# A change to a kernel

A Trainium2 kernel in Tile for eight cores. Each change is traced through the code before it is run; then its result is given, and at the end why.

## The inputs

From the reference program:

~~~python
kernel_name = 'mk_recurrent_d1_jaxref_r8_7eb575'
~~~

The reference program's inputs, by name, type and shape, before any split over the cores:

~~~text
L0_attn_x: bfloat16 [32, 256, 128]
L0_attn_W_q: bfloat16 [128, 128]
L0_attn_b_q: bfloat16 [128]
L0_attn_W_k: bfloat16 [128, 128]
L0_attn_b_k: bfloat16 [128]
L0_attn_W_v: bfloat16 [128, 128]
L0_attn_b_v: bfloat16 [128]
L0_attn_W_o: bfloat16 [128, 128]
L0_attn_b_o: bfloat16 [128]
L0_attn_rel_k_table: bfloat16 [5, 8]
L0_attn_rel_v_table: bfloat16 [5, 8]
L0_ffn_gate_w: bfloat16 [128, 8]
L0_ffn_gate_b: bfloat16 [8]
L0_ffn_w1: bfloat16 [8, 128, 512]
L0_ffn_b1: bfloat16 [8, 512]
L0_ffn_w2: bfloat16 [8, 512, 128]
L0_ffn_b2: bfloat16 [8, 128]
~~~

## The kernel

This version passes the check below.

~~~python
import math
import concourse.bass as bass
import concourse.tile as tile
from concourse import mybir
from concourse.libnrt import PhysicalAddress, get_dma_mask_from_physical, logical_to_physical_core_id
BF = mybir.dt.bfloat16
F32 = mybir.dt.float32
I32 = mybir.dt.int32
U32 = mybir.dt.uint32
ALU = mybir.AluOpType
ACT = mybir.ActivationFunctionType
AX = mybir.AxisListType
B, S, E, H, D = 4, 256, 128, 16, 8
NT = 8
FF, NE = 512, 8
NBLK = 23
NSLOT = NBLK * 128
ROW = 130
WROW = 1028
NEG = -30000.0
SC = 1.0 / math.sqrt(8.0)
def input_shard_spec():
    return {"L0_attn_x": (("core_a", "core_b", "hbm"), None, None)}
def kernel(tc, ins, outs):
    nc = tc.nc
    out = outs[0]
    x = ins["L0_attn_x"]
    V, A, G, T, SY = nc.vector, nc.scalar, nc.gpsimd, nc.tensor, nc.sync
    with (
        tc.sbuf_pool(name="const", bufs=1) as cp,
        tc.sbuf_pool(name="work", bufs=1) as wp,
        tc.sbuf_pool(name="rot", bufs=2) as rp,
        tc.sbuf_pool(name="hid", bufs=6) as hr,
        tc.psum_pool(name="psum", bufs=8) as pp,
        tc.tile_pool(name="dram", bufs=1, space=bass.MemoryType.DRAM) as dp,
    ):
        PS = lambda shape, dt=F32: pp.tile(shape, dt, name="ps")
        sp_order = tc.manual_schedule(engines={mybir.EngineType.SP})
        sp_order.__enter__()
        xt = wp.tile([128, NT, 128], BF, name="xt")
        xv = x[:, :, :].rearrange("b (n p) e -> p (b n) e", p=128)
        SY.dma_start(xt[:, 0:4, :], xv[:, 0:4, :])
        A.dma_start(xt[:, 4:8, :], xv[:, 4:8, :])
        wq = cp.tile([128, 128], BF, name="wq")
        wk = cp.tile([128, 128], BF, name="wk")
        wv = cp.tile([128, 128], BF, name="wv")
        wo = cp.tile([128, 128], BF, name="wo")
        gw = cp.tile([128, NE], BF, name="gw")
        rows = cp.tile([2, 128], BF, name="rows")
        relkT = cp.tile([8, 5], BF, name="relkT")
        relv = cp.tile([128, 5, 8], BF, name="relv")
        bvb = cp.tile([128, 128], BF, name="bvb")
        gbb = cp.tile([128, NE], BF, name="gbb")
        bob = cp.tile([128, 128], BF, name="bob")
        b2 = cp.tile([NE, 128], BF, name="b2")
        SY.dma_start(gw[:], ins["L0_ffn_gate_w"][:, :])
        A.dma_start(gbb[:], ins["L0_ffn_gate_b"][:].partition_broadcast(128))
        SY.dma_start(wq[:], ins["L0_attn_W_q"][:, :])
        A.dma_start(wk[:], ins["L0_attn_W_k"][:, :])
        SY.dma_start(rows[0:1, :], ins["L0_attn_b_q"][:].unsqueeze(0))
        SY.dma_start(rows[1:2, :], ins["L0_attn_b_k"][:].unsqueeze(0))
        SY.dma_start(relkT[:], ins["L0_attn_rel_k_table"][:, :].rearrange("r d -> d r"), allow_slow_non_contiguous=True)
        ident = cp.tile([128, 128], BF, name="ident")
        G.memset(ident[:], 1.0)
        G.affine_select(ident[:], ident[:], pattern=[[1, 128]], compare_op=ALU.is_equal, fill=0.0, base=0, channel_multiplier=-1)
        summ = cp.tile([128, 16], BF, name="summ")
        G.memset(summ[:], 1.0)
        G.affine_select(summ[:], summ[:], pattern=[[-8, 16]], compare_op=ALU.is_ge, fill=0.0, base=0, channel_multiplier=1)
        G.affine_select(summ[:], summ[:], pattern=[[8, 16]], compare_op=ALU.is_ge, fill=0.0, base=7, channel_multiplier=-1)
        seld = cp.tile([8, 16, 8], BF, name="seld")
        G.memset(seld[:], 1.0)
        G.affine_select(seld[:], seld[:], pattern=[[0, 16], [-1, 8]], compare_op=ALU.is_equal, fill=0.0, base=0, channel_multiplier=1)
        xg = dp.tile([NSLOT, ROW], BF, name="xg")
        yd = dp.tile([2048 + NSLOT, 128], BF, name="yd")
        gx = wp.tile([128, NBLK, ROW], BF, name="gx")
        wb = wp.tile([128, NBLK, WROW], BF, name="wb")
        wall = cp.tile([128, NE, WROW], BF, name="wall")
        fid = cp.tile([128, NBLK], I32, name="fid")
        G.iota(fid[:], pattern=[[1, NBLK]], base=2048, channel_multiplier=NBLK)
        G.memset(gx[:].bitcast(I32)[:, :, 0:64], 0)
        G.tensor_copy(gx[:].bitcast(I32)[:, :, 64], fid[:])
        ones = cp.tile([128, 128], BF, name="ones")
        V.memset(ones[:], 1.0)
        mean1 = cp.tile([128, 128], BF, name="mean1")
        V.memset(mean1[:], 1.0 / 128.0)
        CA = cp.tile([128, 1156], BF, name="CA")
        CB = cp.tile([128, 1156], BF, name="CB")
        cview = lambda a: (
            a[:, 0:512].rearrange("p (k c) -> p k c", c=128),
            a[:, 512:640],
            a[:, 640:772].rearrange("p (h c) -> p h c", c=33),
            a[:, 772:1156].rearrange("p (h c) -> p h c", c=96),
        )
        dview = lambda a: (
            a[:, 0:512].rearrange("p (j k) -> p j k", k=128),
            a[:, 512:1024].rearrange("p (j k) -> p j k", k=128),
            a[:, 1024:1156].rearrange("p (h c) -> p h c", c=33),
        )
        ek, bk, tm, bm = cview(CA[0:32, :])
        sd, sj, ts = dview(CB[0:32, :])
        V.memset(CA[0:32, 0:640], 1.0)
        V.memset(CA[0:32, 640:1156], 0.0)
        G.affine_select(ek, ek, pattern=[[-32, 4], [1, 128]], compare_op=ALU.is_equal, fill=0.0, base=0, channel_multiplier=-1)
        G.affine_select(tm, tm, pattern=[[0, 4], [-1, 33]], compare_op=ALU.is_ge, fill=NEG, base=-1, channel_multiplier=1)
        G.affine_select(bm, bm, pattern=[[0, 4], [-1, 96]], compare_op=ALU.is_ge, fill=NEG, base=-1, channel_multiplier=32)
        G.affine_select(bk, bk, pattern=[[1, 128]], compare_op=ALU.is_ge, fill=0.0, base=0, channel_multiplier=-32)
        G.affine_select(bk, bk, pattern=[[-1, 128]], compare_op=ALU.is_ge, fill=0.0, base=31, channel_multiplier=32)
        iota8i = cp.tile([128, 8], I32, name="iota8i")
        G.iota(iota8i[:], pattern=[[1, 8]], base=0, channel_multiplier=0)
        iota8 = cp.tile([128, 8], F32, name="iota8")
        G.tensor_copy(iota8[:], iota8i[:])
        thr = cp.tile([128, 8], F32, name="thr")
        G.tensor_scalar(thr[:], iota8[:], 128.0, None, ALU.mult)
        iotabi = cp.tile([1, NBLK], I32, name="iotabi")
        G.iota(iotabi[:], pattern=[[1, NBLK]], base=0, channel_multiplier=0)
        iotab = cp.tile([1, NBLK], F32, name="iotab")
        G.tensor_copy(iotab[:], iotabi[:])
        upper = cp.tile([128, 128], BF, name="upper")
        G.memset(upper[:], 1.0)
        G.affine_select(upper[:], upper[:], pattern=[[1, 128]], compare_op=ALU.is_gt, fill=0.0, base=0, channel_multiplier=-1)
        ltri = cp.tile([128, 8, 8], F32, name="ltri")
        G.memset(ltri[:], 1.0)
        G.affine_select(ltri[:], ltri[:], pattern=[[1, 8], [-1, 8]], compare_op=ALU.is_gt, fill=0.0, base=0, channel_multiplier=0)
        ids = cp.tile([128, NT, 2], I32, name="ids")
        G.iota(ids[:], pattern=[[128, NT], [1024, 2]], base=0, channel_multiplier=1)
        xr = wp.tile([128, NT, 2, ROW], BF, name="xr")
        G.tensor_copy(xr[:].bitcast(I32)[:, :, :, 64], ids[:])
        b1t = cp.tile([128, NE, 4], BF, name="b1t")
        SY.dma_start(xg[:, :].rearrange("(p j) w -> p j w", p=128), gx[:])
        SY.dma_start(wv[:], ins["L0_attn_W_v"][:, :])
        SY.dma_start(relv[:], ins["L0_attn_rel_v_table"][:, :].partition_broadcast(128))
        SY.dma_start(bvb[:], ins["L0_attn_b_v"][:].partition_broadcast(128))
        for r in range(1, 4):
            SY.dma_start(CA[32 * r : 32 * r + 32, :], CA[0:32, :])
        SY.dma_start(wall[:, :, 0:512], ins["L0_ffn_w1"][:, :, :].rearrange("e h f -> h e f"))
        SY.dma_start(b1t[:], ins["L0_ffn_b1"][:, :].rearrange("e (p c) -> p e c", c=4))
        SY.dma_start(wall[:, :, 512:1024], ins["L0_ffn_w2"][:, :, :].rearrange("e (p c) h -> p e (c h)", c=4))
        G.tensor_scalar(wall[:, :, 1024:1028], b1t[:], -1.0, None, ALU.mult)
        st = wp.tile([128, NT, 6], F32, name="st")
        mv = wp.tile([128, NT, 2], F32, name="mv")
        for n in range(NT):
            V.bn_stats(st[:, n, :], xt[:, n, :])
        for n in range(NT):
            V.bn_aggr(mv[:, n, :], st[:, n, :])
        rstd = wp.tile([128, NT], F32, name="rstd")
        nmr = wp.tile([128, NT], F32, name="nmr")
        ve = wp.tile([128, NT], F32, name="ve")
        half = cp.tile([128, NT], F32, name="half")
        V.memset(half[:], -0.5)
        V.tensor_scalar(ve[:], mv[:, :, 1], 1e-5, None, ALU.add)
        G.tensor_tensor(rstd[:], ve[:], half[:], ALU.pow)
        blk = cp.tile([32, 128], BF, name="blk")
        G.memset(blk[:], 1.0)
        G.affine_select(blk[:], blk[:], pattern=[[1, 128]], compare_op=ALU.is_ge, fill=0.0, base=96, channel_multiplier=-32)
        G.affine_select(blk[:], blk[:], pattern=[[-1, 128]], compare_op=ALU.is_ge, fill=0.0, base=-65, channel_multiplier=32)
        G.affine_select(blk[:], blk[:], pattern=[[1, 128]], compare_op=ALU.is_ge, fill=0.0, base=-32, channel_multiplier=0)
        G.memset(sj, 1.0)
        G.affine_select(sj, sj, pattern=[[-1, 4], [0, 128]], compare_op=ALU.is_equal, fill=0.0, base=0, channel_multiplier=1)
        G.memset(ts, 0.0)
        G.affine_select(ts, ts, pattern=[[0, 4], [1, 33]], compare_op=ALU.is_ge, fill=NEG, base=-2, channel_multiplier=-1)
        G.tensor_tensor(sd, sj, blk[:].unsqueeze(1).to_broadcast([32, 4, 128]), ALU.add)
        EK, BK, TM, BM = cview(CA[:])
        SD, SJ, TS = dview(CB[:])
        mng = wp.tile([128, NT, 4, 32], BF, name="mng")
        G.memset(mng[:], 0.0)
        G.affine_select(mng[:, :, :, 4:7], mng[:, :, :, 4:7], pattern=[[0, NT], [0, 4], [-32, 3]], compare_op=ALU.is_ge, fill=NEG, base=-32, channel_multiplier=1)
        for r in range(1, 4):
            SY.dma_start(CB[32 * r : 32 * r + 32, :], CB[0:32, :])
        SY.dma_start(wo[:], ins["L0_attn_W_o"][:, :])
        SY.dma_start(bob[:], ins["L0_attn_b_o"][:].partition_broadcast(128))
        SY.dma_start(b2[:], ins["L0_ffn_b2"][:, :])
        hm = cp.tile([128, 4], F32, name="hm")
        V.tensor_reduce(hm[:], summ[:].rearrange("p (r j) -> p j r", j=4), axis=AX.X, op=ALU.add)
        bps = PS([128, 2], BF)
        T.transpose(bps[:], rows[:], ident[0:2, 0:2])
        bT = cp.tile([128, 2], F32, name="bT")
        V.tensor_copy(bT[:], bps[:])
        bqs = cp.tile([128, 1], F32, name="bqs")
        V.tensor_scalar(bqs[:], bT[:, 0:1], SC, None, ALU.mult)
        rps = PS([128, 5])
        T.matmul(rps[:], seld[:].rearrange("a h d -> a (h d)"), relkT[:], start=True, stop=True)
        rk = cp.tile([128, 5], F32, name="rk")
        V.tensor_copy(rk[:], rps[:])
        rkd = cp.tile([128, 2], F32, name="rkd")
        V.tensor_scalar(rkd[:, 0:1], rk[:, 2:3], rk[:, 0:1], None, ALU.subtract)
        V.tensor_scalar(rkd[:, 1:2], rk[:, 1:2], rk[:, 0:1], None, ALU.subtract)
        xT = wp.tile([128, NT * 128], BF, name="xT")
        xnTp = wp.tile([128, 2 + NT * 128], BF, name="xnTp")
        V.memset(xnTp[:, 0:2], 0.0)
        xnT = xnTp[:, 2:]
        pst = PS([128, 1024], BF)
        for n in range(NT):
            T.transpose(pst[:, n * 128 : (n + 1) * 128], xt[:, n, :], ident[:])
        A.copy(xT[:], pst[:])
        xn = xr[:, :, 0, 0:128]
        V.scalar_tensor_tensor(nmr[:], mv[:, :, 0], -1.0, rstd[:], ALU.mult, ALU.mult)
        for n in range(NT):
            if n % 4 < 2:
                V.tensor_scalar(xn[:, n, :], xt[:, n, :], mv[:, n, 0:1], rstd[:, n : n + 1], ALU.subtract, ALU.mult)
            else:
                A.activation(xn[:, n, :], xt[:, n, :], ACT.Identity, bias=nmr[:, n : n + 1], scale=rstd[:, n : n + 1])
        for c in range(2):
            pst2 = PS([128, 512], BF)
            for n in range(4):
                T.transpose(pst2[:, n * 128 : (n + 1) * 128], xn[:, 4 * c + n, :], ident[:])
            V.tensor_copy(xnT[:, c * 512 : (c + 1) * 512], pst2[:])
        V.tensor_copy(xr[:, :, 1, 0:128], xn)
        gps = PS([128, 72])
        T.matmul(gps[:, 64:72], ones[:], gw[:], start=True, stop=True)
        for n in range(NT):
            T.matmul(gps[:, n * 8 : n * 8 + 8], xT[:, n * 128 : (n + 1) * 128], gw[:], start=True, stop=True)
        gsb = wp.tile([128, 72], F32, name="gsb")
        V.tensor_copy(gsb[:], gps[:])
        lg = wp.tile([128, NT, 8], F32, name="lg")
        mx8 = wp.tile([128, NT, 8], F32, name="mx8")
        gm = wp.tile([128, NT, 8], F32, name="gm")
        V.tensor_tensor(gm[:], gsb[:, 64:72].unsqueeze(1).to_broadcast([128, NT, 8]), mv[:, :, 0:1].to_broadcast([128, NT, 8]), ALU.mult)
        V.tensor_tensor(lg[:], gsb[:, 0:64].rearrange("p (n e) -> p n e", e=8), gm[:], ALU.subtract)
        V.tensor_tensor(lg[:], lg[:], rstd[:].unsqueeze(2).to_broadcast([128, NT, 8]), ALU.mult)
        V.tensor_tensor(lg[:], lg[:], gbb[:].unsqueeze(1).to_broadcast([128, NT, 8]), ALU.add)
        ix8 = wp.tile([128, NT, 8], U32, name="ix8")
        for n in range(NT):
            V.max(mx8[:, n, :], lg[:, n, :])
            V.max_index(ix8[:, n, :], mx8[:, n, :], lg[:, n, :])
        ixf = wp.tile([128, NT, 2], F32, name="ixf")
        V.tensor_copy(ixf[:], ix8[:, :, 0:2])
        oh = wp.tile([128, NT, 2, 8], F32, name="oh")
        V.tensor_tensor(oh[:], iota8[:].unsqueeze(1).unsqueeze(1).to_broadcast([128, NT, 2, 8]), ixf[:].unsqueeze(3).to_broadcast([128, NT, 2, 8]), ALU.is_equal)
        mskb = wp.tile([128, NT, 8], BF, name="mskb")
        V.tensor_tensor(mskb[:], oh[:, :, 0, :], oh[:, :, 1, :], ALU.add)
        rkp = PS([128, 9, 8])
        T.matmul(rkp[:, 0:8, :], upper[:], mskb[:], start=True, stop=False, skip_group_check=True)
        for n in range(NT):
            T.matmul(rkp[:, n + 1 : 9, :], ones[:], mskb[:, n : n + 1, :].to_broadcast([128, 8 - n, 8]), start=False, stop=True, skip_group_check=True)
        cmp = wp.tile([128, 8, 8], F32, name="cmp")
        nb = wp.tile([128, 8], F32, name="nb")
        V.tensor_tensor(cmp[:], rkp[:, 8, :].unsqueeze(2).to_broadcast([128, 8, 8]), thr[:].unsqueeze(1).to_broadcast([128, 8, 8]), ALU.is_gt)
        V.tensor_reduce(nb[:], cmp[:], axis=AX.X, op=ALU.add)
        cm2 = wp.tile([128, 8, 8], F32, name="cm2")
        bb = wp.tile([128, 8], F32, name="bb")
        V.tensor_tensor(cm2[:], nb[:].unsqueeze(1).to_broadcast([128, 8, 8]), ltri[:], ALU.mult)
        V.tensor_reduce(bb[:], cm2[:], axis=AX.X, op=ALU.add)
        pos = wp.tile([128, NT, 8], F32, name="pos")
        V.scalar_tensor_tensor(pos[:], bb[:].unsqueeze(1).to_broadcast([128, NT, 8]), 128.0, rkp[:, 0:8, :], ALU.mult, ALU.add)
        V.tensor_tensor(oh[:], oh[:], pos[:].unsqueeze(2).to_broadcast([128, NT, 2, 8]), ALU.mult)
        posk = wp.tile([128, NT, 2], F32, name="posk")
        V.tensor_reduce(posk[:], oh[:], axis=AX.X, op=ALU.add)
        slot = wp.tile([128, NT, 2], U32, name="slot")
        V.tensor_copy(slot[:], posk[:])
        bend = wp.tile([1, 8], F32, name="bend")
        V.tensor_tensor(bend[:], bb[0:1, :], nb[0:1, :], ALU.add)
        cm3 = wp.tile([1, NBLK, 8], F32, name="cm3")
        V.tensor_tensor(cm3[:], iotab[:].unsqueeze(2).to_broadcast([1, NBLK, 8]), bend[:].unsqueeze(1).to_broadcast([1, NBLK, 8]), ALU.is_ge)
        ebf = wp.tile([1, NBLK], F32, name="ebf")
        V.tensor_reduce(ebf[:], cm3[:], axis=AX.X, op=ALU.add)
        ebi = wp.tile([1, NBLK], I32, name="ebi")
        V.tensor_scalar(ebi[:], ebf[:], 7.0, None, ALU.min)
        for n in range(NT):
            for k in range(2):
                i_ = G.indirect_dma_start(out=xg[:, :], out_offset=bass.IndirectOffsetOnAxis(ap=slot[:, n, k : k + 1], axis=0), in_=xr[:, n, k, :], in_offset=None)
                tc.declare_no_dep(i_.ins, group="xg", reason="rows are distinct")
                tc.add_to_no_dep_group("xg", i_.ins)
        gxd = xg[:, :].rearrange("(j p) w -> p j w", p=128)
        GR = [(0, 4), (4, 8), (8, 16), (16, 23)]
        for j in range(NBLK):
            if j == 10:
                for a, b in GR:
                    SY.dma_start(gx[:, a:b, :], gxd[:, a:b, :])
            e = SY.value_load(ebi[0:1, j : j + 1], min_val=0, max_val=NE - 1)
            SY.dma_start(wb[:, j, :], wall[:, bass.ds(e, 1), :].rearrange("p a w -> p (a w)"))
        QT = wp.tile([128, 1024], BF, name="QT")
        KT = wp.tile([128, 1024], BF, name="KT")
        Qm = wp.tile([128, 4, 1024], BF, name="Qm")
        for c in range(2):
            sl = slice(c * 512, (c + 1) * 512)
            qp, kp = PS([128, 512]), PS([128, 512])
            T.matmul(qp[:], wq[:], xnT[:, sl], start=True, stop=True)
            T.matmul(kp[:], wk[:], xnT[:, sl], start=True, stop=True)
            A.activation(QT[:, sl], qp[:], ACT.Identity, bias=bqs[:], scale=SC)
            A.activation(KT[:, sl], kp[:], ACT.Identity, bias=bT[:, 1:2], scale=1.0)
            for j in range(4):
                V.tensor_scalar(Qm[:, j, sl], QT[:, sl], hm[:, j : j + 1], None, ALU.mult)
        prd = wp.tile([128, 2, 1024], BF, name="prd")
        bsc = wp.tile([128, NT, 2, 16], F32, name="bsc")
        bvr = cp.tile([128, 3, 128], BF, name="bvr")
        for i in range(3):
            G.tensor_tensor(
                bvr[:, i, :].rearrange("p (h d) -> p h d", d=8),
                bvb[:].rearrange("p (h d) -> p h d", d=8),
                relv[:, i, :].unsqueeze(1).to_broadcast([128, 16, 8]),
                ALU.add,
            )
        Vx = wp.tile([128, 3, NT, 16, 9], BF, name="Vx")
        V.memset(Vx[:, :, :, :, 8:9], 1.0)
        def values():
            for i in (2, 1, 0):
                for hf in range(2):
                    vp = PS([128, 4, 128])
                    T.matmul(vp[:], mean1[:], bvr[:, i : i + 1, :].to_broadcast([128, 4, 128]), start=True, stop=False, skip_group_check=True)
                    for n in range(4):
                        o = 2 + (4 * hf + n) * 128 - (1 if i == 1 else 0)
                        T.matmul(vp[:, n, :], xnTp[:, o : o + 128], wv[:], start=False, stop=True, skip_group_check=True)
                    A.copy(Vx[:, i, 4 * hf : 4 * hf + 4, :, 0:8], vp[:].rearrange("p n (h d) -> p n h d", d=8))
        def bands():
            V.memset(prd[:, 1, 0:1], 0.0)
            V.scalar_tensor_tensor(prd[:, 0, :], KT[:], rkd[:, 0:1], QT[:], ALU.add, ALU.mult)
            V.scalar_tensor_tensor(prd[:, 1, 1:1024], KT[:, 0:1023], rkd[:, 1:2], QT[:, 1:1024], ALU.add, ALU.mult)
            bnp = PS([128, NT, 2, 16])
            for n in range(NT):
                for i in range(2):
                    T.matmul(bnp[:, n, i, :], prd[:, i, n * 128 : (n + 1) * 128], summ[:], start=True, stop=True)
            V.tensor_copy(bsc[:], bnp[:])
            for n in range(0, NT, 2):
                V.memset(bsc[0:1, n, 1, :], NEG)
        mxr = wp.tile([128, NT, 16], F32, name="mxr")
        mT = wp.tile([128, 1024], BF, name="mT")
        bs2 = wp.tile([128, NT, 2, 16], F32, name="bs2")
        be = wp.tile([128, NT, 2, 16], BF, name="be")
        zz = wp.tile([128, 2, NT, 16, 9], BF, name="zz")
        RG = lambda r: slice(32 * r, 32 * r + 32)
        MORD = [(1, 0, 0), (1, 1, 0), (1, 2, 0), (1, 3, 0), (1, 0, 1), (1, 1, 1), (1, 2, 1), (1, 3, 1), (0, 0, 0), (0, 1, 0), (0, 2, 0), (0, 3, 0)]
        EORD = [(w, (r + 2) % 4, p) for w, r, p in MORD]
        def mtile(b, wide, r, jp):
            sp = PS([128, 512])
            rs, ops, c0 = RG(r), [], b * 256
            if wide:
                v, nh, j0, q0, w, d0 = sp[:].rearrange("p (j c) -> p j c", c=256), 2, 2 * jp, c0 + 128, 256, 128
            else:
                v, nh, j0, q0, w, d0 = sp[:].rearrange("p (j c) -> p j c", c=128), 4, 0, c0, 128, 0
            for jj in range(nh):
                ops.append((v[:, jj, :], Qm[rs, j0 + jj, q0 : q0 + 128], KT[rs, c0 : c0 + w]))
            ops.append((v[:, :, d0 + 32 : d0 + 128], BK[rs, :], BM[rs, 0:nh, :]))
            for kk in range(4):
                lo = 1 if (kk == 0 and not wide) else 0
                ops.append((v[:, :, d0 + 32 * kk - 1 + lo : d0 + 32 * kk + 32], EK[rs, kk, :], TM[rs, 0:nh, lo:33]))
            def fin():
                h0 = 4 * r + j0
                V.tensor_reduce(mxr[:, 2 * b + wide, h0 : h0 + nh], v, axis=AX.X, op=ALU.max)
            return ops, fin
        def etile(b, P0, P1, wide, r, jp):
            sp = PS([128, 512])
            rs, ops, c0 = RG(r), [], b * 256
            if wide:
                nh, j0 = 2, 2 * jp
                v = sp[:].rearrange("p (j c) -> p j c", c=256)
                for jj in range(2):
                    ops.append((v[:, jj, :], KT[rs, c0 : c0 + 128], Qm[rs, j0 + jj, c0 : c0 + 256]))
                for jj in range(2):
                    ops.append((v[:, jj, 0:128], SD[rs, j0 + jj, :], mT[rs, c0 : c0 + 128]))
                    ops.append((v[:, jj, 128:256], SJ[rs, j0 + jj, :], mT[rs, c0 + 128 : c0 + 256]))
            else:
                nh, j0 = 4, 0
                v = sp[:].rearrange("p (j c) -> p j c", c=128)
                for j in range(4):
                    ops.append((v[:, j, :], KT[rs, c0 + 128 : c0 + 256], Qm[rs, j, c0 + 128 : c0 + 256]))
                for j in range(4):
                    ops.append((v[:, j, :], SD[rs, j, :], mT[rs, c0 + 128 : c0 + 256]))
            for kk in range(4):
                w = 32 if (kk == 3 and not wide) else 33
                ops.append((v[:, :, 32 * kk : 32 * kk + w], EK[rs, kk, :], TS[rs, 0:nh, 0:w]))
            def fin():
                h0 = 4 * r + j0
                A.activation((P0 if wide else P1)[:, h0 : h0 + nh, :], v, ACT.Exp)
            return ops, fin
        def emit(tiles):
            lists = [t[0] for t in tiles]
            for i in range(max(len(l) for l in lists)):
                for l in lists:
                    if i < len(l):
                        o, lh, rh = l[i]
                        T.matmul(o, lh, rh, start=i == 0, stop=i == len(l) - 1, skip_group_check=True)
            for t in tiles:
                t[1]()
        def after_max(b):
            n0 = 2 * b
            for i in range(2):
                V.tensor_tensor(mxr[:, n0 : n0 + 2, :], mxr[:, n0 : n0 + 2, :], bsc[:, n0 : n0 + 2, i, :], ALU.max)
            v4 = lambda ap: ap.rearrange("p n (r j) -> p n r j", j=4)
            V.tensor_scalar(mng[:, n0 : n0 + 2, :, 0:4], v4(mxr[:, n0 : n0 + 2, :]), -1.0, None, ALU.mult)
            mps = PS([128, 256], BF)
            for k in range(2):
                T.transpose(mps[:, k * 128 : (k + 1) * 128], mng[:, n0 + k].rearrange("p r k -> p (r k)"), ident[:])
            A.copy(mT[:, b * 256 : (b + 1) * 256], mps[:])
            for i in range(2):
                V.tensor_tensor(v4(bs2[:, n0 : n0 + 2, i, :]), v4(bsc[:, n0 : n0 + 2, i, :]), mng[:, n0 : n0 + 2, :, 0:4], ALU.add)
            A.activation(be[:, n0 : n0 + 2], bs2[:, n0 : n0 + 2], ACT.Exp)
            for i, vi in ((0, 2), (1, 1)):
                for k in range(2):
                    (V if b == 0 else G).tensor_tensor(zz[:, i, n0 + k], Vx[:, vi, n0 + k], be[:, n0 + k, i, :].unsqueeze(2).to_broadcast([128, 16, 9]), ALU.mult)
        s = wp.tile([128, NT, 128], F32, name="s")
        rden = wp.tile([128, NT, 16], F32, name="rden")
        def pv(b, P0, P1):
            O = rp.tile([128, 2, 16, 8], BF, name="O")
            for qb in range(2):
                n = 2 * b + qb
                op = PS([128, 16, 9])
                for i in range(2):
                    T.matmul(op[:], ident[:], zz[:, i, n], start=i == 0, stop=False, skip_group_check=True)
                for h in range(H):
                    T.matmul(op[:, h, :], P0[:, h, qb * 128 : qb * 128 + 128], Vx[:, 0, 2 * b, h, :], start=False, stop=qb == 0, skip_group_check=True)
                    if qb:
                        T.matmul(op[:, h, :], P1[:, h, :], Vx[:, 0, 2 * b + 1, h, :], start=False, stop=True, skip_group_check=True)
                V.reciprocal(rden[:, n, :], op[:, :, 8])
                V.tensor_tensor(O[:, qb], op[:, :, 0:8], rden[:, n, :].unsqueeze(2).to_broadcast([128, 16, 8]), ALU.mult)
            otp = PS([128, 256], BF)
            for k in range(2):
                T.transpose(otp[:, k * 128 : (k + 1) * 128], O[:, k].rearrange("p h d -> p (h d)"), ident[:])
            OT = rp.tile([128, 256], BF, name="OT")
            A.copy(OT[:], otp[:])
            sp = PS([128, 2, 128])
            T.matmul(sp[:], mean1[:], bob[:].unsqueeze(1).to_broadcast([128, 2, 128]), start=True, stop=False, skip_group_check=True)
            for k in range(2):
                T.matmul(sp[:, k, :], OT[:, k * 128 : (k + 1) * 128], wo[:], start=False, stop=True, skip_group_check=True)
            A.activation(s[:, 2 * b : 2 * b + 2, :], sp[:], ACT.Copy, scale=0.5)
        yg = wp.tile([128, NBLK, 128], BF, name="yg")
        xgT = wp.tile([128, NBLK, 128], BF, name="xgT")
        fC = wp.tile([128, NT, 128], F32, name="fC")
        def consts_of_experts():
            eye8 = cp.tile([128, 8, 8], BF, name="eye8")
            G.memset(eye8[:], 1.0)
            G.affine_select(eye8[:], eye8[:], pattern=[[1, 8], [-1, 8]], compare_op=ALU.is_equal, fill=0.0, base=0, channel_multiplier=0)
            b1z = wp.tile([128, NE, 4, 8], BF, name="b1z")
            G.tensor_tensor(b1z[:], b1t[:].unsqueeze(3).to_broadcast([128, NE, 4, 8]), eye8[:].unsqueeze(2).to_broadcast([128, NE, 4, 8]), ALU.mult)
            cps = PS([8, 128])
            for e in range(NE):
                for c in range(4):
                    T.matmul(cps[:], b1z[:, e, c, :], wall[:, e, 512 + 128 * c : 640 + 128 * c], start=e + c == 0, stop=e * c == 21)
            Cst = wp.tile([8, 128], BF, name="Cst")
            V.tensor_tensor(Cst[:], cps[:], b2[:], ALU.add)
            mkT = wp.tile([8, 1024], BF, name="mkT")
            mkp = PS([8, 1024], BF)
            for n in range(NT):
                T.transpose(mkp[:, n * 128 : (n + 1) * 128], mskb[:, n, :], ident[:])
            A.copy(mkT[:], mkp[:])
            for hf in range(2):
                ap_ = PS([128, 4, 128])
                for n in range(4):
                    T.matmul(ap_[:, n, :], mkT[:, (4 * hf + n) * 128 : (4 * hf + n + 1) * 128], Cst[:], start=n == 0, stop=True, skip_group_check=True)
                A.copy(fC[:, 4 * hf : 4 * hf + 4, :], ap_[:])
        def ffn():
            h1s = {}
            def mm2(j0, j1):
                yp = PS([128, 2, 128])
                for j in range(j0, j1):
                    h1 = h1s[j]
                    for c in range(4):
                        T.matmul(yp[:, j - j0, :], h1[:, c, :], wb[:, j, 512 + 128 * c : 640 + 128 * c], start=c == 0, stop=c == 3, skip_group_check=True)
                A.copy(yg[:, j0:j1, :], yp[:, 0 : j1 - j0, :])
                for j in range(j0, j1):
                    i_ = G.indirect_dma_start(out=yd[:, :], out_offset=bass.IndirectOffsetOnAxis(ap=gx[:, j, 128:130].bitcast(U32), axis=0), in_=yg[:, j, :], in_offset=None)
                    tc.declare_no_dep(i_.ins, group="yd", reason="rows are distinct")
                    tc.add_to_no_dep_group("yd", i_.ins)
            done = 0
            for a, b in GR:
                tp = PS([128, 8, 128], BF)
                for j in range(a, b):
                    T.transpose(tp[:, j - a, :], gx[:, j, 0:128], ident[:])
                A.copy(xgT[:, a:b, :], tp[:, 0 : b - a, :])
                for j in range(a, b):
                    hp = PS([128, 4, 128])
                    w = wb[:, j, 0:512].rearrange("p (f c) -> p c f", c=4)
                    for c in range(4):
                        T.matmul(hp[:, c, :], w[:, c, :], xgT[:, j, :], start=True, stop=True, skip_group_check=True)
                    h1 = hr.tile([128, 4, 128], BF, name="h1")
                    V.tensor_tensor(h1[:], hp[:], wb[:, j, 1024:1028].unsqueeze(2).to_broadcast([128, 4, 128]), ALU.max)
                    h1s[j] = h1
                    while done + 2 <= j:
                        mm2(done, done + 2)
                        done += 2
                    yield
            while done < NBLK:
                mm2(done, min(done + 2, NBLK))
                done += 2
        fg = ffn()
        LAG, FFN_AT = 16, 26
        PP = {}
        blocks = 0
        for t in range(0, 48 + LAG, 2):
            quad, pm, pe = [], None, None
            for m in (t, t + 1):
                if m < 48:
                    quad.append(mtile(m // 12, *MORD[m % 12]))
                    pm = m
            for e in (t - LAG, t - LAG + 1):
                if 0 <= e < 48:
                    b = e // 12
                    if e % 12 == 0:
                        P0 = rp.tile([128, 16, 256], BF, name="P0")
                        P1 = rp.tile([128, 16, 128], BF, name="P1")
                        PP[b] = (P0, P1)
                    quad.append(etile(b, *PP[b], *EORD[e % 12]))
                    pe = e
            emit(quad)
            if t == 2:
                bands()
            if t == 6:
                values()
            if t == 14:
                consts_of_experts()
            if pm is not None and pm % 12 == 11:
                after_max(pm // 12)
            if pe is not None and pe % 12 == 11:
                pv(pe // 12, *PP[pe // 12])
            if t >= FFN_AT:
                want = -(-NBLK * (t - FFN_AT + 2) // (48 + LAG - 4 - FFN_AT))
                while blocks < min(want, NBLK):
                    next(fg, None)
                    blocks += 1
        for _ in fg:
            pass
        sp_order.__exit__(None, None, None)
        th = wp.tile([128, NT, 128], F32, name="th")
        f = fC
        yy = wp.tile([128, 2, NT, 128], BF, name="yy")
        for k in range(2):
            (SY, A)[k].dma_start(yy[:, k], yd[k * 1024 : (k + 1) * 1024, :].rearrange("(n p) e -> p n e", p=128))
        res = wp.tile([128, NT, 128], BF, name="res")
        ov = out[:, :, :].rearrange("b (n p) e -> p (b n) e", p=128)
        rcv = [wp.tile([128, 7, 2, 128], BF, name=f"rcv{b}") for b in range(B)]
        cc_ = tc.collective(replica_groups=[list(range(8))], shared_outs=[r[:] for r in rcv], sems=B)
        cc = cc_.__enter__()
        for b in range(B):
            ns = slice(2 * b, 2 * b + 2)
            V.tensor_tensor(th[:, ns], yy[:, 0, ns], yy[:, 1, ns], ALU.add)
            V.tensor_tensor(f[:, ns], th[:, ns], fC[:, ns], ALU.add)
            A.activation(th[:, ns], f[:, ns], ACT.Tanh, scale=0.5)
            G.tensor_tensor(f[:, ns], s[:, ns], f[:, ns], ALU.mult)
            V.scalar_tensor_tensor(f[:, ns], th[:, ns], 1.0, f[:, ns], ALU.add, ALU.mult)
            V.tensor_tensor(res[:, ns], f[:, ns], xt[:, ns], ALU.add)
            SY.dma_start(ov[:, ns, :], res[:, ns, :])
            for arm in tc.SwitchCoreId([mybir.EngineType.Pool, mybir.EngineType.SP]):
                me = arm.logical % 8
                base = arm.logical - me
                if me:
                    dst = logical_to_physical_core_id(base, arm.node_id_4, trn_type="TRN2")
                    pa = PhysicalAddress.from_phys(dst, node_id=arm.node_id_4)
                    full = get_dma_mask_from_physical(arm.pa.phys, dst)
                    eng = [k for k in range(16) if full >> k & 1][:8]
                    cc.remote_dma(rcv[b][:, me - 1], res[:, ns], remote_sem=cc.sems[b], pid=pa.pnc, routing_id=pa.rid, dma_engine_mask=sum(1 << k for k in eng))
                else:
                    if b == 0:
                        cc.wait_entry_barrier(synchronizes=[r[:] for r in rcv])
                    cc.wait_inc(cc.sems[b], 56, acquire=[rcv[b][:]])
                    for k in range(2):
                        SY.dma_start(ov[:, 8:64, :].rearrange("p (r n) e -> p r n e", n=8)[:, :, 2 * b + k, :], rcv[b][:, :, k, :])
        cc_.__exit__(None, None, None)
~~~

## The check

Each version is built for the chip and then run in the instruction-level simulator with its race detector on. The run must end, and the outputs must be finite and agree with the reference within bounds. A version can fail by a data race, a semaphore race, a deadlock, NaN or inf, wrong values, a read of memory that it has not written, or a refusal by the build. The simulator fills memory that was never written with NaN and refuses most reads of bytes that still belong to an earlier tile. Tile gives a tile its slot at its first write; tiles of one tag take their slots in the order in which the code first writes them, while other ready work may be reordered; a deadlock over slots is found when the kernel is built.

## Change 1, to the kernel above

~~~diff
--- before.py
+++ after.py
@@ -31,10 +31,13 @@
         tc.sbuf_pool(name="work", bufs=1) as wp,
         tc.sbuf_pool(name="rot", bufs=2) as rp,
         tc.sbuf_pool(name="hid", bufs=6) as hr,
-        tc.psum_pool(name="psum", bufs=8) as pp,
+        tc.psum_pool(name="psm", bufs=2) as pm_,
+        tc.psum_pool(name="pse", bufs=2) as pe_,
+        tc.psum_pool(name="psh", bufs=2) as ph_,
+        tc.psum_pool(name="psx", bufs=2) as px_,
         tc.tile_pool(name="dram", bufs=1, space=bass.MemoryType.DRAM) as dp,
     ):
-        PS = lambda shape, dt=F32: pp.tile(shape, dt, name="ps")
+        PS = lambda shape, dt=F32, pool=px_: pool.tile(shape, dt, name="ps")
         sp_order = tc.manual_schedule(engines={mybir.EngineType.SP})
         sp_order.__enter__()
         xt = wp.tile([128, NT, 128], BF, name="xt")
@@ -188,7 +191,7 @@
         xnTp = wp.tile([128, 2 + NT * 128], BF, name="xnTp")
         V.memset(xnTp[:, 0:2], 0.0)
         xnT = xnTp[:, 2:]
-        pst = PS([128, 1024], BF)
+        pst = PS([128, 1024], BF, pool=pm_)
         for n in range(NT):
             T.transpose(pst[:, n * 128 : (n + 1) * 128], xt[:, n, :], ident[:])
         A.copy(xT[:], pst[:])
@@ -200,12 +203,12 @@
             else:
                 A.activation(xn[:, n, :], xt[:, n, :], ACT.Identity, bias=nmr[:, n : n + 1], scale=rstd[:, n : n + 1])
         for c in range(2):
-            pst2 = PS([128, 512], BF)
+            pst2 = PS([128, 512], BF, pool=ph_)
             for n in range(4):
                 T.transpose(pst2[:, n * 128 : (n + 1) * 128], xn[:, 4 * c + n, :], ident[:])
             V.tensor_copy(xnT[:, c * 512 : (c + 1) * 512], pst2[:])
         V.tensor_copy(xr[:, :, 1, 0:128], xn)
-        gps = PS([128, 72])
+        gps = PS([128, 72], pool=pe_)
         T.matmul(gps[:, 64:72], ones[:], gw[:], start=True, stop=True)
         for n in range(NT):
             T.matmul(gps[:, n * 8 : n * 8 + 8], xT[:, n * 128 : (n + 1) * 128], gw[:], start=True, stop=True)
@@ -228,7 +231,7 @@
         V.tensor_tensor(oh[:], iota8[:].unsqueeze(1).unsqueeze(1).to_broadcast([128, NT, 2, 8]), ixf[:].unsqueeze(3).to_broadcast([128, NT, 2, 8]), ALU.is_equal)
         mskb = wp.tile([128, NT, 8], BF, name="mskb")
         V.tensor_tensor(mskb[:], oh[:, :, 0, :], oh[:, :, 1, :], ALU.add)
-        rkp = PS([128, 9, 8])
+        rkp = PS([128, 9, 8], pool=ph_)
         T.matmul(rkp[:, 0:8, :], upper[:], mskb[:], start=True, stop=False, skip_group_check=True)
         for n in range(NT):
             T.matmul(rkp[:, n + 1 : 9, :], ones[:], mskb[:, n : n + 1, :].to_broadcast([128, 8 - n, 8]), start=False, stop=True, skip_group_check=True)
@@ -273,7 +276,7 @@
         Qm = wp.tile([128, 4, 1024], BF, name="Qm")
         for c in range(2):
             sl = slice(c * 512, (c + 1) * 512)
-            qp, kp = PS([128, 512]), PS([128, 512])
+            qp, kp = PS([128, 512], pool=pm_), PS([128, 512], pool=pe_)
             T.matmul(qp[:], wq[:], xnT[:, sl], start=True, stop=True)
             T.matmul(kp[:], wk[:], xnT[:, sl], start=True, stop=True)
             A.activation(QT[:, sl], qp[:], ACT.Identity, bias=bqs[:], scale=SC)
@@ -295,7 +298,7 @@
         def values():
             for i in (2, 1, 0):
                 for hf in range(2):
-                    vp = PS([128, 4, 128])
+                    vp = PS([128, 4, 128], pool=ph_)
                     T.matmul(vp[:], mean1[:], bvr[:, i : i + 1, :].to_broadcast([128, 4, 128]), start=True, stop=False, skip_group_check=True)
                     for n in range(4):
                         o = 2 + (4 * hf + n) * 128 - (1 if i == 1 else 0)
@@ -320,8 +323,8 @@
         RG = lambda r: slice(32 * r, 32 * r + 32)
         MORD = [(1, 0, 0), (1, 1, 0), (1, 2, 0), (1, 3, 0), (1, 0, 1), (1, 1, 1), (1, 2, 1), (1, 3, 1), (0, 0, 0), (0, 1, 0), (0, 2, 0), (0, 3, 0)]
         EORD = [(w, (r + 2) % 4, p) for w, r, p in MORD]
-        def mtile(b, wide, r, jp):
-            sp = PS([128, 512])
+        def mtile(b, wide, r, jp, pool):
+            sp = PS([128, 512], pool=pool)
             rs, ops, c0 = RG(r), [], b * 256
             if wide:
                 v, nh, j0, q0, w, d0 = sp[:].rearrange("p (j c) -> p j c", c=256), 2, 2 * jp, c0 + 128, 256, 128
@@ -337,8 +340,8 @@
                 h0 = 4 * r + j0
                 V.tensor_reduce(mxr[:, 2 * b + wide, h0 : h0 + nh], v, axis=AX.X, op=ALU.max)
             return ops, fin
-        def etile(b, P0, P1, wide, r, jp):
-            sp = PS([128, 512])
+        def etile(b, P0, P1, wide, r, jp, pool):
+            sp = PS([128, 512], pool=pool)
             rs, ops, c0 = RG(r), [], b * 256
             if wide:
                 nh, j0 = 2, 2 * jp
@@ -416,17 +419,16 @@
         xgT = wp.tile([128, NBLK, 128], BF, name="xgT")
         fC = wp.tile([128, NT, 128], F32, name="fC")
         def consts_of_experts():
-            eye8 = cp.tile([128, 8, 8], BF, name="eye8")
-            G.memset(eye8[:], 1.0)
-            G.affine_select(eye8[:], eye8[:], pattern=[[1, 8], [-1, 8]], compare_op=ALU.is_equal, fill=0.0, base=0, channel_multiplier=0)
-            b1z = wp.tile([128, NE, 4, 8], BF, name="b1z")
-            G.tensor_tensor(b1z[:], b1t[:].unsqueeze(3).to_broadcast([128, NE, 4, 8]), eye8[:].unsqueeze(2).to_broadcast([128, NE, 4, 8]), ALU.mult)
-            cps = PS([8, 128])
+            cps = PS([128, 8])
             for e in range(NE):
                 for c in range(4):
-                    T.matmul(cps[:], b1z[:, e, c, :], wall[:, e, 512 + 128 * c : 640 + 128 * c], start=e + c == 0, stop=e * c == 21)
+                    T.matmul(cps[:, e : e + 1], wall[:, e, 512 + 128 * c : 640 + 128 * c], b1t[:, e, c : c + 1], start=e + c == 0, stop=c == 3, skip_group_check=True)
+            CT_ = wp.tile([128, 8], BF, name="CT_")
+            V.tensor_copy(CT_[:], cps[:])
+            ctp = PS([8, 128], BF)
+            T.transpose(ctp[:], CT_[:], ident[:])
             Cst = wp.tile([8, 128], BF, name="Cst")
-            V.tensor_tensor(Cst[:], cps[:], b2[:], ALU.add)
+            V.tensor_tensor(Cst[:], ctp[:], b2[:], ALU.add)
             mkT = wp.tile([8, 1024], BF, name="mkT")
             mkp = PS([8, 1024], BF)
             for n in range(NT):
@@ -457,7 +459,7 @@
                     T.transpose(tp[:, j - a, :], gx[:, j, 0:128], ident[:])
                 A.copy(xgT[:, a:b, :], tp[:, 0 : b - a, :])
                 for j in range(a, b):
-                    hp = PS([128, 4, 128])
+                    hp = PS([128, 4, 128], pool=ph_)
                     w = wb[:, j, 0:512].rearrange("p (f c) -> p c f", c=4)
                     for c in range(4):
                         T.matmul(hp[:, c, :], w[:, c, :], xgT[:, j, :], start=True, stop=True, skip_group_check=True)
@@ -472,40 +474,50 @@
                 mm2(done, min(done + 2, NBLK))
                 done += 2
         fg = ffn()
-        LAG, FFN_AT = 16, 26
+        LAG, FFN_AT = 16, 24
         PP = {}
-        blocks = 0
-        for t in range(0, 48 + LAG, 2):
-            quad, pm, pe = [], None, None
-            for m in (t, t + 1):
-                if m < 48:
-                    quad.append(mtile(m // 12, *MORD[m % 12]))
-                    pm = m
-            for e in (t - LAG, t - LAG + 1):
-                if 0 <= e < 48:
+        blocks, m, e = 0, 0, 0
+        for step in range(100):
+            if m >= 48 and e >= 48:
+                break
+            em = m - LAG > e or m >= 48
+            if em and m < 48:
+                kinds = [("m", pm_), ("m", pm_), ("e", pe_), ("e", pe_)]
+            elif m < 48:
+                kinds = [("m", pm_), ("m", pm_), ("m", pe_), ("m", pe_)]
+            else:
+                kinds = [("e", pm_), ("e", pm_), ("e", pe_), ("e", pe_)]
+            quad, ends = [], []
+            for kind, pool in kinds:
+                if kind == "m":
+                    quad.append(mtile(m // 12, *MORD[m % 12], pool))
+                    if m % 12 == 11:
+                        ends.append((after_max, (m // 12,)))
+                    m += 1
+                else:
                     b = e // 12
                     if e % 12 == 0:
                         P0 = rp.tile([128, 16, 256], BF, name="P0")
                         P1 = rp.tile([128, 16, 128], BF, name="P1")
                         PP[b] = (P0, P1)
-                    quad.append(etile(b, *PP[b], *EORD[e % 12]))
-                    pe = e
+                    rot = 0 if len(set(k for k, _ in kinds)) == 1 else 2
+                    w_, r_, p_ = MORD[e % 12]
+                    quad.append(etile(b, *PP[b], w_, (r_ + rot) % 4, p_, pool))
+                    if e % 12 == 11:
+                        ends.append((pv, (b, *PP[b])))
+                    e += 1
             emit(quad)
-            if t == 2:
+            if step == 0:
                 bands()
-            if t == 6:
+            for fn, a in ends:
+                fn(*a)
+            if step == 3:
                 values()
-            if t == 14:
+            if step == 4:
                 consts_of_experts()
-            if pm is not None and pm % 12 == 11:
-                after_max(pm // 12)
-            if pe is not None and pe % 12 == 11:
-                pv(pe // 12, *PP[pe // 12])
-            if t >= FFN_AT:
-                want = -(-NBLK * (t - FFN_AT + 2) // (48 + LAG - 4 - FFN_AT))
-                while blocks < min(want, NBLK):
+            if m > FFN_AT:
+                for _ in range(2):
                     next(fg, None)
-                    blocks += 1
         for _ in fg:
             pass
         sp_order.__exit__(None, None, None)
~~~

### Trace

1. The diff, hunk by hunk.
 - Pools: one `psum` pool with `bufs=8` becomes `psm`, `pse`, `psh`, `psx` with `bufs=2` each. `PS` takes a pool and defaults to `px_`.
 - `pst` goes to `pm_`, `pst2` to `ph_`, `gps` to `pe_`, `rkp` to `ph_`, `qp` to `pm_`, `kp` to `pe_`, `vp` to `ph_`.
 - `mtile` and `etile` take a pool argument.
 - `consts_of_experts`: `eye8` and `b1z` are gone. `cps` becomes [128, 8], `CT_` [128, 8] BF is new, and so is `ctp` [8, 128] BF in PSUM.
 - `hp` goes to `ph_`. `FFN_AT` goes from 26 to 24.
 - Main loop: four tiles per step from `kinds`. The positions of `bands`, `values`, `consts_of_experts`, `after_max`, `pv` and the expert blocks change. No semaphore is touched by hand.

2. PSUM space. Four pools of two slots make eight banks. Every tile named `ps` is at most 2 KiB: [128, 512] F32 is 2048 bytes, [128, 1024] BF is 2048 bytes, and `tp` [128, 8, 128] BF is 2048 bytes. The Trainium skill's PSUM page gives eight banks of 2 KiB per partition, so the total fits exactly.

3. Could a pool of two slots deadlock? In `emit`, each pool gets two tiles per step. Both are drained by `fin` (`V.tensor_reduce` or `A.activation`) before the next step writes that pool again. In `pv`, two `op` tiles, `otp` and `sp` pass through `px_`, and each is read out before a later tile needs its slot. `hp` is drained by `V.tensor_tensor(h1[:], hp[:], ...)`; `h1` has six slots, while `while done + 2 <= j` keeps at most about three alive. No cycle appears in the printed order.

4. Loop counts. At m = 0, 4, 8, 12, 16 the test `m - LAG > e` is false (16 - 16 > 0 is false), so steps 0 to 4 are pure m: 0-3, 4-7, 8-11, 12-15, 16-19. At m = 20, 4 > 0 holds, and mixed steps run with a gap of 20 until m = 48, e = 28 (14 steps). Then e goes 28 to 48 in five pure steps. All 48 of each kind are emitted, well under 100 steps.

5. Does the changing `rot` skip a head group? For e = 24..27 the step is mixed, so `rot` = 2 and r = 2, 3, 0, 1 with p = 0. For e = 28..31 `rot` = 0 and r = 0..3 with p = 1. For 32..35 the narrow tiles take r = 0..3. Changes of `rot` fall on whole groups of four, so P0 and P1 are fully covered.

6. Row groups within a step. At m = 20, 21 (index 8, 9) r = 0, 1; at e = 0, 1 with `rot` 2, r = 2, 3. At m = 22, 23 r = 2, 3; at e = 2, 3 r = 0, 1. Four row tiles land in four different banks, so within a step two row tiles never share one.

7. `consts_of_experts`. `cps[:, e]` gets the sum over c and p of w2 row (4p+c) times `b1t[p, e, c]`: lhsT [128, 128], rhs [128, 1], out [128, 1]. Only the first matmul has `start`. The skill's PSUM page says this clears the bits over the bank and quadrants, so columns e ≥ 1 overwrite at c = 0 and accumulate afterwards. `ctp` is a BF transpose of [128, 8] with unit step and 128 elements, and a Vector read of a 2-byte PSUM source is allowed. The result matches the old `Cst` apart from one extra rounding in `CT_`. `b1t` and `wall` are loaded earlier on SP.

8. Who writes what `after_max` reads? It needs `mxr`, `bsc`, `mng` and `Vx`. `bsc` comes from `bands()` at step 0. `mxr` for b = 0 comes from tiles 0-11, done at step 2. At step 2, m runs 8, 9, 10, 11, and `m % 12 == 11` appends `(after_max, (0,))`. After `emit(quad)`, `for fn, a in ends: fn(*a)` calls `after_max(0)` in that same step 2.

9. Has `Vx` been written by then? Before the loop only `V.memset(Vx[:, :, :, :, 8:9], 1.0)` wrote it. Components 0:8 are written by `A.copy(Vx[:, i, 4 * hf : 4 * hf + 4, :, 0:8], ...)` inside `values()`, which the new code calls under `if step == 3:`, after the `ends` of step 3. So `after_max(0)` at step 2 precedes `values()` by a full step. In the earlier code, `values()` ran at t = 6 and `after_max(0)` at t = 10.

10. What `after_max(0)` reads. For i, vi = (0, 2), (1, 1) and k = 0, 1 it emits `V.tensor_tensor(zz[:, i, n0 + k], Vx[:, vi, n0 + k], be..., ALU.mult)`. The source is `Vx[:, 2, 0..1]` and `Vx[:, 1, 0..1]`, all 9 columns per head, of which 8 have no writer earlier in the program. Could reordering rescue it? Tile derives dependencies from trace order: the later `A.copy` is a write after a read and must wait for the multiply. So the unwritten bytes are read on every schedule. `Vx` has its own bufs=1 slot, so no earlier contents make it valid.

11. Consequence: the bytes are NaN fill, and if the read were let through, `zz` for tiles 0 and 1 would become NaN, and `pv(0)` would add it into `op` through the `ident` matmul. NaN would then follow the read.

12. Remaining places. `after_max(1)` runs at m = 23, after `values()`, so blocks 1 to 3 are sound. `etile` for block 0 starts at m = 20, after `mT` is written at step 2. `pv(0)` runs at e = 11, after `values()`. `P0` for b = 2 starts at e = 24, after `pv(0)`. The expert generator yields twice per step once m > 24, and the rest drains in `for _ in fg`.

13. Weighing. One fault stands: `after_max(0)` reads `Vx` before `values()` writes it, certain on every schedule. The read of never-written SBUF comes first, so the forecast is the unwritten read, with NaN as the nearest other label.

Verdict before the run: it reads memory that it has not written, or goes out of bounds (chance of passing: 3 in 100).

### Result

The version read memory that it had not written, or went out of bounds.

~~~text
concourse.bass_interp.WorkerFailure: Worker process crashed during simulation: 1 (exit code 1), 2 (exit code 1), 3 (exit code 1), 4 (exit code 1), 5 (exit code 1), 6 (exit code 1), 7 (exit code 1), 8 (exit code 1)
Worker 1 raised RuntimeError: Attempt to read data for sbuf tensor Vx_696 (id: 80) accessed memory that's partially uninitialized
(The other workers' errors are in this exception's `raised`, and on stderr.)
~~~

## Trying a fix

Step 9 of the trace found this fault. The message's `Vx_696` is the tile `Vx`, "partially uninitialized" because only column 8 was set. `if step == 3:` puts `values()` after `after_max(0)`; the repair places it before step 2's `ends`.

~~~diff
--- before.py
+++ after.py
@@ -512,5 +512,5 @@
             for fn, a in ends:
                 fn(*a)
-            if step == 3:
+            if step == 1:
                 values()
             if step == 4:
~~~

Step 1 has no `ends`, so `values()` now writes components 0:8 of `Vx` before `after_max(0)` in step 2. Its inputs `xnTp`, `wv` and `bvr` are all produced before the loop. Its six `vp` tiles use only `ph_`, whose earlier `pst2` and `rkp` have printed readers, and space is unchanged. What remains is a fault hidden by the first, such as the extra rounding in `CT_` or a slot order, which looks unlikely. Chance of passing: 90 in 100.

The patched version passed the check.

The run confirms that `values()` at step 1 ends the unwritten read; it was not run on a chip. The patch cures the fault and adds no wait beyond the needed one. It gives up the change's later place for `values()`: the call again follows the tiles up to m = 7, as it did at `t == 6` before the change. Calling it in step 2 before `for fn, a in ends:` would mend the order too. No run tested the change's other hunks alone.

## Why change 1 failed

The deciding rule comes from the code and Tile's dependency tracking: a write traced after a read waits for that read, so no schedule can put the copy first. Before the change, `values()` at `t == 6` preceded `after_max(0)` at t = 10.

A chip would be harmed (not run): leftover SBUF bytes would enter `zz`, then `op` through the `ident` matmul, corrupting tiles 0 and 1.

The trace in hindsight. The forecast was right. Steps 8 to 10 decided it.

Step 12 is false at "the rest drains in `for _ in fg`". `m > FFN_AT` first holds at step 7 of the loop (m = 26), so its steps 7 to 23 make 34 `next` calls. The generator yields 23 times, and the 24th call, at step 18, runs the one `mm2` call left, `mm2(22, 23)`, and ends it. The final loop finds nothing left.

The other counts hold on recount: 5 + 14 + 5 steps, a gap of 20, and `rot` changing only at e = 28. The failing version got through the build, where a deadlock over slots would be found, so step 3 stands. Its run stopped too early to settle the other doubts; the patched version's pass covers them in the simulator only.

To carry over. When a change re-times helper calls in an unrolled Tile loop, list for each helper the tiles it reads and the step in which their writer is traced, checking sub-ranges such as `0:8` against `8:9`, because a writer traced later cannot be scheduled ahead of the read.
